# A change to a kernel

A Trainium2 kernel in Tile. Each change is traced through the code before it is run; then its result is given, and at the end why.

## The inputs

From the reference program:

~~~python
kernel_name = 'mk_gps_d4_gnn_r8_b511d7'
~~~

The reference program's inputs, by name, type and shape:

~~~text
x: float32 [512, 768]
src: int32 [8704]
dst: int32 [8704]
edge_attr_256: float32 [8704, 256]
edge_type_3: int32 [8704]
edge_type_4: int32 [8704]
L0_gnn_Wn: float32 [768, 768]
L0_gnn_bn: float32 [768]
L0_gnn_We: float32 [768, 256]
L0_gnn_be: float32 [768]
L0_gnn_W1: float32 [3, 768, 1536]
L0_gnn_b1: float32 [3, 768]
L0_gnn_ln_g: float32 [3, 768]
L0_gnn_ln_b: float32 [3, 768]
L0_gnn_W2: float32 [3, 768, 768]
L0_gnn_b2: float32 [3, 768]
L0_gnn_Wqkv: float32 [2304, 768]
L0_gnn_bqkv: float32 [2304]
L0_gnn_Wo: float32 [768, 768]
L0_gnn_bo: float32 [768]
L0_mix_qkv_w: float32 [2304, 768]
L0_mix_qkv_b: float32 [2304]
L0_mix_proj_w: float32 [768, 768]
L0_mix_proj_b: float32 [768]
L0_mix_rf: float32 [256, 96]
L0_ffn_Ws: float32 [768, 8]
L0_ffn_bs: float32 [8]
L0_ffn_W1: float32 [8, 768, 384]
L0_ffn_b1: float32 [8, 384]
L0_ffn_W2: float32 [8, 384, 768]
L0_ffn_b2: float32 [8, 768]
L1_gnn_W1: float32 [3, 768, 768]
L1_gnn_q1: float32 [768, 4]
L1_gnn_k1: float32 [768, 4]
L1_gnn_b1: float32 [768]
L1_gnn_W2: float32 [3, 768, 768]
L1_gnn_q2: float32 [768, 1]
L1_gnn_k2: float32 [768, 1]
L1_gnn_b2: float32 [768]
L1_mix_W_qkv: float32 [768, 2304]
L1_mix_W_proj: float32 [768, 768]
L1_mix_b_proj: float32 [768]
L1_mix_gamma: float32 [768]
L1_mix_beta: float32 [768]
L1_mix_random_features: float32 [256, 64]
L1_ffn_in_weight: float32 [384, 768]
L1_ffn_in_bias: float32 [384]
L1_ffn_out_weight: float32 [384, 768]
L2_gnn_W1: float32 [4, 768, 768]
L2_gnn_root1: float32 [768, 768]
L2_gnn_b1: float32 [768]
L2_gnn_W2: float32 [4, 768, 768]
L2_gnn_root2: float32 [768, 768]
L2_gnn_b2: float32 [768]
L2_gnn_W3: float32 [4, 768, 768]
L2_gnn_root3: float32 [768, 768]
L2_gnn_b3: float32 [768]
L2_mix_w_qkv: float32 [768, 2304]
L2_mix_w_proj: float32 [768, 768]
L2_mix_b_proj: float32 [768]
L2_ffn_Wg: float32 [768, 8]
L2_ffn_W1: float32 [8, 768, 384]
L2_ffn_b1: float32 [8, 384]
L2_ffn_W2: float32 [8, 384, 768]
L2_ffn_b2: float32 [8, 768]
L3_gnn_W_fc: float32 [64, 64]
L3_gnn_attn_l: float32 [12, 64]
L3_gnn_attn_r: float32 [12, 64]
L3_gnn_W_res: float32 [64, 64]
L3_mix_w_qkv: float32 [768, 2304]
L3_mix_w_proj: float32 [768, 768]
L3_mix_b_proj: float32 [768]
L3_ffn_gate_weight: float32 [16, 768]
L3_ffn_Wg: float32 [16, 3072, 768]
L3_ffn_Wu: float32 [16, 3072, 768]
L3_ffn_Wd: float32 [16, 768, 3072]
L3_ffn_Ws_g: float32 [1536, 768]
L3_ffn_Ws_u: float32 [1536, 768]
L3_ffn_Ws_d: float32 [768, 1536]
~~~

## The kernel

This version passes the check below. Parts that the changes do not touch are left out, as marked.

~~~python
from contextlib import ExitStack, nullcontext
import numpy as np
import concourse.bass as bass
import concourse.tile as tile
from concourse import mybir
from concourse._compat import with_exitstack
from concourse.masks import make_identity
F32 = mybir.dt.float32
BF16 = mybir.dt.bfloat16
F32R = mybir.dt.float32r
I16 = mybir.dt.int16
I32 = mybir.dt.int32
U8 = mybir.dt.uint8
AF = mybir.ActivationFunctionType
OP = mybir.AluOpType
# ... lines 16 to 18 left out
P = 128
N = 512
NT = N // P
D = 768
KC = D // P
# ... lines 24 to 34 left out
TIMES = 4096.0
# ... lines 36 to 49 left out
def _packed(w):
    m = w.shape[1] // HW
    w = w.reshape(w.shape[0], m, 4, 96)
    whole, cut = w[:, :, :3], w[:, :, 3].reshape(-1, m, 3, 32)
# ... lines 54 to 139 left out
    at, off = {}, 0
    for n, m in cols.items():
        at[n] = (off, m.shape[1])
# ... lines 143 to 145 left out
class Net:
    def __init__(self, ctx, tc, dram, at, out):
        self.tc, self.nc, self.d, self.at, self.out = tc, tc.nc, dram, at, out
        nc = self.nc
        self.cw = ExitStack()
        edge = self.cw.enter_context(tc.tile_pool(name="edge", bufs=1, side="right"))
        self.edge = edge.tile([P, 120], F32, name="edge")
        self.wp = self.cw.enter_context(tc.tile_pool(name="wp", bufs=6, side="right"))
        self.keep = ctx.enter_context(tc.tile_pool(name="keep", bufs=1))
        self.small = ctx.enter_context(tc.tile_pool(name="small", bufs=4))
        self.cr = ExitStack()
        self.rowp = self.cr.enter_context(tc.tile_pool(name="rowp", bufs=2, side="right"))
# ... lines 158 to 178 left out
        self.ones = keep.tile([P, P], F32, name="ones")
# ... lines 180 to 205 left out
    def ps(self):
        return self.pp.tile([P, 512], F32, tag="ps", name="ps")
# ... lines 208 to 217 left out
    def w(self, ap, pool=None):
# ... lines 219 to 221 left out
        if self.gate is not None:
# ... lines 223 to 228 left out
    def wk(self, ap, pool=None):
        return self.w(ap, pool).rearrange("p (k n) -> p k n", k=KC)
    def wr(self, ap, pool=None):
        return self.w(ap, pool).rearrange("p (k n) -> p k n", k=3)
    def row(self, ap, n=D, parts=1):
        t = self.rowp.tile([8, D], F32, tag="row", name="row")
        self.nc.gpsimd.dma_start(t[:parts, :n], ap)
        return t
    def bias(self, ap, n=D):
        t = self.row(ap, n)
        mid = self.rowp.tile([1, D], BF16, name="mid", bufs=1)
# ... lines 240 to 243 left out
    def parts(self, out, row, rest, mid, copies, sub):
        n = row.shape[0]
        copies[0](out[:n], row)
        sub(rest, row, out[:n])
        copies[1](mid, rest)
        sub(out[64 : 64 + n], rest, mid)
# ... lines 250 to 256 left out
        t = pool.tile([P, D], F32, name=name)
        self.nc.gpsimd.dma_start(t, bass.AP(tensor=ap.tensor, offset=ap.offset, ap=[[0, P], [1, D]]))
        return t
    def fm(self, blocks, xT, done, nbs=None):
        for nb in range(blocks.shape[0]) if nbs is None else nbs:
            ws = [self.wk(blocks[nb, kb]) for kb in range(blocks.shape[1])]
            for f in range(3):
# ... lines 264 to 269 stand in the diff
            for t in range(NT):
                p = self.ps()
                pairs = [(xT[k][:, t * P : (t + 1) * P], ws[k // KC][:, k % KC, :]) for k in range(len(xT))]
                if bias is not None:
                    o = nb * HW - bias_at
                    pairs.append((self.spread(0), bias[:, o : o + HW]))
                self.acc(p[:, :HW], pairs)
                done(t, nb, p[:, :HW])
    def acc(self, out, pairs):
        for n, (a, b) in enumerate(pairs):
            i = self.nc.tensor.matmul(out, a, b, start=n == 0, stop=n == len(pairs) - 1)
        return i
    def narrow(self, w, xs):
        p = self.ps()
        for k in range(KC):
            g = 32 * (k % 4)
            self.nc.tensor.matmul(p[g : g + 32], w[:, k, :], xs[k], start=k < 4, stop=k + 4 >= KC)
# ... lines 287 to 299 left out
    def to_fm(self, x, out):
        ps = [self.ps() for _ in range(KC)]
# ... lines 302 to 306 left out
    def to_fm_last(self, x, out):
        nc, cut = self.nc, (NT - 1) * P
        ps = [self.ps() for _ in range(KC)]
# ... lines 310 to 312 left out
        for f in (0, 1, 3, 4):
            i = nc.scalar.copy(out[:, f, :cut], ps[f][:, :cut])
        with self.tc.issue_after(self.scaled):
            for f in (2, 5):
                nc.vector.tensor_copy(out[:, f, :cut], ps[f][:, :cut])
        for f in range(0, KC, 3):
# ... lines 319 to 321 left out
            at = out[:, f : f + 3, cut:], p[:, :HW].rearrange("p (k n) -> p k n", k=3)
            if f:
                nc.vector.tensor_copy(*at)
            else:
                with self.tc.issue_after(i.ins):
                    i = nc.scalar.copy(*at)
        return i.ins
    def to_tm(self, xT, done):
        for t in range(NT):
            for nb in range(2):
# ... lines 332 to 334 left out
                done(t, nb, p[:, :HW])
# ... lines 336 to 350 left out
        self.scaled = nc.vector.tensor_scalar(out[:, t, :], x[:, t, :], mv[:, 0:1], r, OP.subtract, OP.mult).ins
    def add_x(self, t, nb, p):
        xs = self.x[:, t, nb * HW : (nb + 1) * HW]
# ... lines 354 to 360 left out
        add = one.tile([P, EJ], F32, name="add")
# ... lines 362 to 368 left out
    def counts(self, AT, EFT, meanwhile, then):
# ... lines 370 to 374 left out
        with ExitStack() as c:
# ... lines 376 to 388 left out
            top, total, check, high, bad = (self.edge[:, a:b] for a, b in ((0, 8), (8, 18), (18, 22), (22, 23), (23, 27)))
            nc.gpsimd.memset(total[:, 9:10], 0.0)
            def turned(t, acc):
# ... lines 392 to 401 left out
            def digits(k):
                A = AT[:, k, :]
                held = [whole[:, n, k, :].bitcast(U8).rearrange("p (n b) -> p b n", b=4)[:, :3, :] for n in range(2)]
                S = dg.tile([P, 4, N], F32, name="S", bufs=1)
                nc.scalar.copy(S[:, :3, :], held[0])
                R = dg.tile([P, 3, N], BF16, name="R", bufs=1)
# ... lines 408 to 475 left out
    def counts_any(self, AT, EFT):
        nc, tc = self.nc, self.tc
        with ExitStack() as c:
# ... lines 479 to 488 left out
            def finish(h, t, n, a1, b1, a0, b0):
# ... lines 490 to 498 left out
                R = res.tile([P, 3, N], I16, name="R")
# ... lines 500 to 554 left out
    def degrees(self, c0, after, AT, EFT):
# ... lines 556 to 567 left out
        for f in range(KC):
            p = self.ps()
            self.acc(p, [(we[:, k, f * P : (f + 1) * P], EFT[:, k, :]) for k in range(2)])
            nc.vector.scalar_tensor_tensor(EFP[:, f, :], deg, self.col("g0_be", f), p, OP.mult, OP.add)
        return EFP
    def mix0(self, xnT, checked):
        nc, tc, d = self.nc, self.tc, self.d
        scale = 96 ** -0.5
        xs = self.chunks(xnT)
        with ExitStack() as outer, ExitStack() as c:
            attn = outer.enter_context(tc.tile_pool(name="m0_attn", bufs=1)).tile([P, NT, D], F32, name="attn")
            one = c.enter_context(tc.tile_pool(name="m0_one", bufs=1))
            two = c.enter_context(tc.tile_pool(name="m0_two", bufs=2))
# ... lines 581 to 590 left out
            with tc.issue_after(self.after):
                bv = self.bias(d["m0_bv"])
            self.tm(d["m0_wqkv"], xs, put_v, bv, nbs=(4, 5), bias_at=2 * D)
            checked()
            for g in range(2):
# ... lines 596 to 598 left out
                for s, b in ((0, "m0_bq"), (1, "m0_bk")):
                    self.heads(d["m0_wqkv"][2 * s + g, 0], xs, qk[:96, s], b, g, scale)
                    sq = []
                    for h in range(4):
                        sq.append(two.tile([96, N], F32, name="sq", bufs=4))
# ... lines 604 to 609 left out
                for h in range(4):
                    hh = g * 4 + h
                    fk = two.tile([P, NT, 256], F32, name="fk")
                    for u in range(2):
# ... lines 614 to 617 left out
                        nc.scalar.activation(fk[:, 2 * u : 2 * u + 2, :], p.rearrange("p (t m) -> p t m", t=2), AF.Exp)
                    fq = two.tile([P, 2, N], F32, name="fq")
                    for m in range(2):
                        p = self.ps()
                        self.acc(p, [(rf[:, m * P : (m + 1) * P], qk[:, 0, h, :])])
                        nc.scalar.activation(fq[:, m, :], p, AF.Exp)
# ... lines 624 to 639 left out
                    nc.vector.reciprocal(r, r)
                    nc.vector.tensor_mul(attn[:, :, hh * 96 : (hh + 1) * 96], p[:, :, :96],
                                         r.to_broadcast([P, NT, 96]))
            c.close()
            with tc.issue_after(self.after):
                self.project(outer, attn, "m0")
    def heads(self, block, xs, out, b, g, scale):
        w = self.wk(block)
        for i in range(3):
            p = self.ps()
            self.acc(p, [(w[:, k, i * P : (i + 1) * P], xs[k]) for k in range(KC)])
# ... lines 651 to 658 stand in the diff
        nc, tc, d = self.nc, self.tc, self.d
        with ExitStack() as c:
            one = c.enter_context(tc.tile_pool(name="g0_one", bufs=1))
            nodes = one.tile([P, NT, D], F32, name="nodes")
            def put_nodes(t, nb, p):
                self.copy(nodes[:, t, nb * HW : (nb + 1) * HW], p)
            self.fm(d["g0_wn"], self.chunks(xnT),
                    lambda f, p: nc.vector.tensor_scalar(nodesT[:, f, :], p, self.col("g0_bn", f), None, OP.add))
            self.to_tm(nodesT, put_nodes)
            with tc.tile_pool(name="g0_l", bufs=1) as lp:
                for l in range(3):
# ... lines 670 to 680 left out
                    for f in range(KC):
# ... lines 682 to 684 left out
                        nc.scalar.activation(hT[:, f, :], p, AF.Relu, bias=self.col("g0_lb", l * KC + f),
                                             scale=self.col("g0_lg", l * KC + f))
                    self.fm(d["g0_w2"][l], self.chunks(hT),
# ... lines 688 to 691 left out
    def attention0(self, nodesT):
        nc, tc, d = self.nc, self.tc, self.d
        ns = self.chunks(nodesT)
        with ExitStack() as c:
            att = c.enter_context(tc.tile_pool(name="g0_att", bufs=1))
            two = c.enter_context(tc.tile_pool(name="g0_two", bufs=2))
            self.padded(self.wq1, 1, 4)
            masks = self.masks(c.enter_context(tc.tile_pool(name="mk", bufs=2)))
            v = att.tile([P, NT, D], F32, name="v")
            aT = att.tile([P, KC, N], F32, name="aT")
            self.tm(d["g0_wqkv"], ns, lambda t, nb, p: self.copy(v[:, t, (nb - 4) * HW : (nb - 3) * HW], p),
                    self.bias(d["g0_bv"]), nbs=(4, 5), bias_at=2 * D)
            for g in range(2):
                qk = att.tile([96, 2, 4, N], F32, name="qk")
                for s, b, scale in ((0, "g0_bq", 96 ** -0.5), (1, "g0_bk", 1.0)):
                    self.heads(d["g0_wqkv"][2 * s + g, 0], ns, qk[:, s], b, g, scale)
                for h in range(4):
# ... lines 709 to 711 left out
                    for t in range(NT):
# ... lines 713 to 716 left out
                        nc.scalar.activation(pr[:, t, :], p, AF.Exp, bias=m, accum_out=s)
                        nc.vector.reciprocal(s, s)
                        nc.vector.tensor_scalar(pr[:, t, :], pr[:, t, :], s, None, OP.mult)
                    for _ in range(2):
                        next(masks)
# ... lines 722 to 729 left out
                    if h < 3:
                        self.copy(aT[:96, 3 * g + h, :], p[:96])
                    else:
                        for i in range(3):
                            self.copy(aT[96:, 3 * g + i, :], p[32 * i : 32 * i + 32])
            self.tm(d["g0_wo"], self.chunks(aT), self.add_x, self.bias(d["g0_bo"]))
    def moe(self, f, act, xn, xnT, wg, bs=None, fill=None, later=None):
        nc, tc, d = self.nc, self.tc, self.d
        E, NA, NB = 8, 9, NT + 7
        with ExitStack() as c:
            one = c.enter_context(tc.tile_pool(name=f + "_one", bufs=1))
            two = c.enter_context(tc.tile_pool(name=f + "_two", bufs=2))
# ... lines 742 to 747 left out
            xs = self.chunks(xnT)
# ... lines 749 to 789 left out
            end = one.tile([P, E], F32, name="end")
# ... lines 791 to 800 left out
            at = one.tile([P, NT, E], F32, name="at")
# ... lines 802 to 813 left out
            slot = one.tile([P, NT], I32, name="slot")
# ... lines 815 to 879 left out
            def gather(i):
                xb = two.tile([P, D], F32, name="xb", bufs=3)
                return xb, nc.gpsimd.indirect_dma_start(
                    out=xb, out_offset=None, in_=there, in_offset=bass.IndirectOffsetOnAxis(ap=who[:, i : i + 1], axis=0))
# ... lines 884 to 891 left out
            def turned(xb):
# ... lines 893 to 934 left out
            for i in range(NA - 1):
# ... lines 936 to 940 left out
                after = send(pick, W2, i + 1)
# ... lines 942 to 954 left out
            for t in range(NT):
                ys.append(two.tile([P, D], F32, name="yb", bufs=NT))
# ... lines 957 to 976 left out
            held = None
            def end():
                t, mv, r = held
                turn(V.reciprocal, r, r)
                turn(V.scalar_tensor_tensor, mv[:, 0:1], mv[:, 0:1], -1.0, r, OP.mult, OP.mult)
                nc.scalar.activation(xn[:, t, :], self.x[:, t, :], AF.Identity, bias=mv[:, 0:1], scale=r)
            for t in range(NT):
# ... lines 984 to 998 left out
                held = t, mv, r
            end()
    def masks(self, mp):
        nc = self.nc
        self.M16 = self.dp.tile([4, P, NT, N], BF16, name="M16")
        for r in range(4):
            C = mp.tile([P, NT, N], I16, name="C")
# ... lines 1006 to 1011 left out
                p = self.pp.tile([P, 2 * N], BF16, tag="ps", name="ps")
# ... lines 1013 to 1019 left out
    def edge_softmax(self, c, qk, qk3, R, H, name):
        nc = self.nc
        one = c.enter_context(self.tc.tile_pool(name=name + "_es1", bufs=1))
        two = c.enter_context(self.tc.tile_pool(name=name + "_es2", bufs=2))
        q, k = qk[:, :, :, :H], qk[:, :, :, H:]
        top = one.tile([P, NT, R, H], F32, name="top")
# ... lines 1026 to 1038 left out
        def ready():
# ... lines 1040 to 1057 left out
    def edge_rows(self, one, two, q, k, k2, top, rows, mid, R, H):
        nc = self.nc
        low = one.tile([P, NT, R, H], F32, name="low")
# ... lines 1061 to 1081 left out
        rest = two.tile([P, N], F32, name="e0")
        self.parts(rows, p[:n], rest[:n], mid, self.copies, nc.vector.tensor_sub)
    def mix1(self, aT, xnT):
        nc, tc, d = self.nc, self.tc, self.d
        xs = self.chunks(xnT)
        with ExitStack() as c:
            one = c.enter_context(tc.tile_pool(name="m1_one", bufs=1))
            two = c.enter_context(tc.tile_pool(name="m1_two", bufs=2))
# ... lines 1090 to 1095 left out
            attn = one.tile([P, NT, D], F32, name="attn")
# ... lines 1097 to 1143 left out
        one = c.enter_context(self.tc.tile_pool(name="m1_end", bufs=1, side="right"))
        ga = self.bcast(one, d["m1_ga"], "ga")
        be = self.bcast(one, d["m1_be"], "be")
# ... lines 1147 to 1193 left out
    def rgat(self, xT, l, H, V, C, done, between=None):
        nc, tc, d = self.nc, self.tc, self.d
        F, J = D // H, 6 * H
        with ExitStack() as c:
# ... lines 1198 to 1204 left out
            mp = c.enter_context(tc.tile_pool(name=f"g1_{l}m", bufs=2))
            masks = []
            for r in range(3):
                masks.append(mp.tile([P, NT, N], BF16, name="mask"))
                nc.gpsimd.dma_start(masks[r], self.M16[r])
            most, ready, head, mid = self.edge_softmax(c, qk, qk3, 3, H, f"g1_{l}")
# ... lines 1211 to 1243 left out
            if H > 1:
                for h in range(H):
                    out = [self.ps()[:, : 2 * (F + 1)].rearrange("p (a f) -> p a f", a=2) for _ in range(2)]
                    for n in range(3 * NT):
                        _, r, s, w = made.pop(0)
# ... lines 1249 to 1255 left out
                    for u in range(2):
# ... lines 1257 to 1259 left out
                        for a in range(2):
                            done(2 * u + a, h * F, out[u][:, a, :F], z[:, a, :])
            else:
                parts = [(HW, D + 1), (0, HW)]
                for ts in ((0, 1), (2, 3)):
                    out = {(t, i): self.ps() for t in ts for i in range(2)}
                    for n, (_, r, s, w) in enumerate(made):
# ... lines 1267 to 1270 left out
                    for t in ts:
                        z = self.small.tile([P, 1], F32, name="z")
                        nc.vector.tensor_scalar(z, out[t, 0][:, HW : HW + 1], 1e-16, None, OP.add)
                        nc.vector.reciprocal(z, z)
                        for i, (a, b) in enumerate(parts):
                            done(t, a, out[t, i][:, : min(b, D) - a], z)
    def gnn1(self, V1, xnT):
        nc, tc, d = self.nc, self.tc, self.d
        with ExitStack() as c:
            one = c.enter_context(tc.tile_pool(name="g1_one", bufs=1))
            C = one.tile([P, NT, 3, N], I16, name="C")
            for t in range(NT):
                nc.gpsimd.dma_start(C[:, t], self.R16[t])
# ... lines 1284 to 1286 left out
            def turned(fs):
# ... lines 1288 to 1292 left out
            def between(i, n):
                if n == 6 and i:
                    turned(((0,), (1, 2), (3,))[i - 1])
            def put(t, o, p, z):
                at = slice(o, o + p.shape[1])
                nc.vector.scalar_tensor_tensor(h[:, t, at], p, z, b1[:, at], OP.mult, OP.add)
                if t % 2:
# ... lines 1300 to 1302 left out
                    nc.scalar.activation(ex, ex, AF.Exp)
                    nc.vector.scalar_tensor_tensor(h[:, ts, at], ex, -1.0, h[:, ts, at], OP.add, OP.max)
            in_parts, turn2 = self.fold(self.padded(one.tile([P, KC, 32], F32, name="wq"), 2, 1), 2, 1)
            with tc.tile_pool(name="g1_ex", bufs=2) as self.elu:
                self.rgat(xnT, 1, 4, V1, C, put, between)
            V2 = one.tile([P, KC, 32], F32, name="V2")
            nc.gpsimd.memset(V2, 0.0)
            with tc.tile_pool(name="g1_vt", bufs=1) as temp:
# ... lines 1311 to 1313 left out
                turned((4, 5))
# ... lines 1315 to 1318 left out
            def put2(t, o, p, z):
                xs = self.x[:, t, o : o + p.shape[1]]
                nc.vector.scalar_tensor_tensor(xs, p, z, xs, OP.mult, OP.add)
            self.rgat(hT, 2, 1, V2, C, put2)
    def ffn1(self):
        nc, tc, d = self.nc, self.tc, self.d
        with tc.tile_pool(name="f1", bufs=1) as one:
            xn = one.tile([P, NT, D], F32, name="xn")
            xnT = one.tile([P, KC, N], F32, name="xnT")
            self.norm(self.x, xn)
            self.to_fm(xn, xnT)
            w1, w2 = self.wk(d["f1_w1"]), self.wr(d["f1_w2"])
            hT = one.tile([P, 3, N], F32, name="hT")
            for f in range(3):
                p = self.ps()
                self.acc(p, [(w1[:, k, f * P : (f + 1) * P], xnT[:, k, :]) for k in range(KC)])
                nc.scalar.activation(hT[:, f, :], p, AF.Gelu, bias=self.col("f1_b1", f))
            for t in range(NT):
                for nb in range(2):
                    p = self.ps()
# ... lines 1339 to 1350 stand in the diff
            nc.gpsimd.memset(v[:, :, :, P : P + 1], 1.0)
            attn = one.tile([P, NT, D], F32, name="attn")
            def elu1(out, p):
                n = p.shape[1]
                e = two.tile([P, N], F32, name="e")
# ... lines 1356 to 1365 stand in the diff
                p = self.ps()
                self.acc(p[:, : P + 1], [(k[:, t, f * P : (f + 1) * P], v[:, t, f, :]) for t in range(NT)])
                for a in range(2):
                    rows = slice(64 * a, 64 * a + 64)
                    self.copy(kv[rows, f, rows], p[rows, rows])
                    self.copy(kv[rows, f, P + a : P + a + 1], p[rows, P : P + 1])
            for t in range(NT):
                for f in range(KC):
                    p = self.ps()
                    self.acc(p[:, : P + 2], [(qT[:, f, t * P : (t + 1) * P], kv[:, f, :])])
                    z = self.small.tile([P, 2, 1], F32, name="z2")
# ... lines 1377 to 1390 stand in the diff
        top, low, dif = (out[:, i] for i in range(3))
        w = w[:, :, f * P : (f + 1) * P]
        self.cut(top, w)
# ... lines 1394 to 1399 stand in the diff
                p = self.ps()
# ... lines 1401 to 1412 stand in the diff
            for t in range(NT):
                nc.gpsimd.dma_start(C[:, t], self.S32[t])
            nc.scalar.copy(ones, self.ones)
            sums = xn.rearrange("p t d -> p (t d)").rearrange("p (f n) -> p f n", f=KC)
            def split(t, nb, v):
# ... lines 1418 to 1455 stand in the diff
                            nc.tensor.matmul(outs[o], w[:, i, k], ops[:, i, k, :], start=n == 0 and i + k == 0,
                                             stop=n == 4 and i + k == KC)
                    def rest(o, w):
                        p = self.ps()
                        self.acc(p, [(w[:, 2, k], ops[:, 2, k, :]) for k in range(KC)])
                        if n:
                            nc.vector.scalar_tensor_tensor(sums[:, o, :], p, -1.0 / TIMES, sums[:, o, :], OP.mult, OP.add)
                        else:
                            nc.vector.tensor_scalar(sums[:, o, :], p, -1.0 / TIMES, None, OP.mult)
                        if n == 4:
                            nc.vector.scalar_tensor_tensor(sums[:, o, :], outs[o], 1.0 + 1.0 / TIMES, sums[:, o, :], OP.mult, OP.add)
                            nc.scalar.activation(xnT[:, o, :], sums[:, o, :], AF.Relu if l < 2 else AF.Identity,
                                                 bias=self.col(f"g2_b{l + 1}", o))
                    first = [(0, k) for k in range(KC - 1)] + [(1, k) for k in range(KC - 2)]
                    last = [(0, KC - 1), (1, KC - 2), (1, KC - 1)]
                    for os in ((0, 1), (2,), (3,), (4,), (5,)):
                        ws = []
                        for _ in os:
                            ready.append(next(slices, None))
                            ws.append(ready.pop(0))
                        for pairs in (first, last):
                            for o, w in zip(os, ws):
# ... lines 1478 to 1503 stand in the diff
                    product(r + 1)
                if l < 2:
                    self.to_tm_halves(xnT, split)
                else:
                    self.to_tm(xnT, self.add_x)
    def gnn2_any(self, xn, xnT):
        nc, tc, d = self.nc, self.tc, self.d
        with ExitStack() as c:
            one = c.enter_context(tc.tile_pool(name="g2_one", bufs=1))
            two = c.enter_context(tc.tile_pool(name="g2_two", bufs=2))
            C = one.tile([P, NT, 4, N], F32, name="C")
            for t in range(NT):
                nc.gpsimd.dma_start(C[:, t], self.S32[t])
            inv = one.tile([P, 4, N], F32, name="inv")
            h, hT = xn, xnT
            for l in range(3):
                outs = [self.ps() for _ in range(KC)]
                def product(blocks, xT, first, last):
                    for nb in range(2):
                        w = self.wk(blocks[nb, 0])
                        for f in range(3):
                            for k in range(KC):
# ... lines 1526 to 1532 stand in the diff
                        self.acc(p, [(h[:, t, at], C[:, t, r, :]) for t in range(NT)])
                        nc.vector.tensor_mul(aT[:, f, :], inv[:, r, :], p)
                    return aT
                product(d[f"g2_r{l + 1}"], hT, True, False)
                if l == 0:
                    for r in range(4):
                        p = self.ps()
# ... lines 1540 to 1550 stand in the diff
                                         bias=self.col(f"g2_b{l + 1}", f))
                hT = new
                if l == 2:
                    self.to_tm(hT, self.add_x)
                else:
                    self.to_tm(hT, lambda t, nb, p: self.copy(h[:, t, nb * HW : (nb + 1) * HW], p))
    def last_two(self, xn, xnT, out, V):
        nc, tc, d = self.nc, self.tc, self.d
        there = self.dp.tile([N, D], F32, name="f3_there")
        xs = self.chunks(xnT)
        with ExitStack() as c:
            one = c.enter_context(tc.tile_pool(name="m3_one", bufs=1))
            two = c.enter_context(tc.tile_pool(name="m3_two", bufs=2))
            self.to_fm(xn, xnT)
            beside = self.gnn3(c, xnT, V)
            next(beside)
# ... lines 1567 to 1571 left out
            def put(f, p):
# ... lines 1573 to 1579 left out
                for _ in range(2):
                    next(beside, None)
            self.fm(d["m3_wqkv"], xs, put, nbs=(0, 1, 2, 3))
            nc.scalar.activation(rn, s[:, 1], AF.Sqrt)
            nc.vector.reciprocal(rn, rn)
# ... lines 1585 to 1587 left out
            nc.vector.reciprocal(f0, f0)
            nc.vector.tensor_mul(f0, f0, rn[:, 0])
            for f in range(KC):
                q, k = qk[:, 0, f, :], qk[:, 1, f, :]
                nc.scalar.activation(k, k, AF.Copy, scale=rn[:, 1, f : f + 1])
                nc.vector.scalar_tensor_tensor(q, q, f0[:, f : f + 1], k, OP.mult, OP.mult)
                nc.gpsimd.tensor_mul(q, q, k)
            self.fm(d["m3_wqkv"], xs, put, nbs=(4, 5))
            ws = [self.wk(d["m3_wp"][nb, 0]) for nb in range(2)]
            bias = self.bias(d["m3_bp"])
            ready = []
            for t in range(NT):
                for nb in range(2):
# ... lines 1601 to 1604 left out
                    for _ in range(2):
                        over = next(beside, True)
                if over:
                    while len(ready) <= t:
                        u = len(ready)
                        self.norm1(self.x, out, u)
                        nc.gpsimd.dma_start(there[u * P : (u + 1) * P, :], out[:, u, :])
                        ready.append(t)
            assert over
        return there
    def fold3(self, one):
        nc, d = self.nc, self.d
        H = 12
# ... lines 1618 to 1632 left out
    def gnn3(self, c, xnT, V):
        nc, tc, d = self.nc, self.tc, self.d
        H, E = 12, 64
        one = c.enter_context(tc.tile_pool(name="g3_one", bufs=1))
        two = c.enter_context(tc.tile_pool(name="g3_two", bufs=2))
        C = one.tile([P, NT, 1, N], I16, name="C")
# ... lines 1639 to 1654 left out
        most, ready, head, mid = self.edge_softmax(c, qk, qk3, 1, H, "g3")
# ... lines 1656 to 1673 left out
        for _ in ready():
            yield
            yield
        def gather(h, w):
            p = self.ps()
            for t in range(NT):
                self.acc(p[:, t * 65 : (t + 1) * 65],
                         [(w[s][:, t * P : (t + 1) * P], ft[:, s, h, :]) for s in range(NT)])
            p = p[:, : NT * 65].rearrange("p (t d) -> p t d", t=NT)
            z = self.small.tile([P, NT, 1], F32, name="z3")
            nc.vector.tensor_scalar(z, p[:, :, 64:65], 0.5, None, OP.max)
            nc.vector.reciprocal(z, z)
            ag = two.tile([P, NT, E], F32, name="ag")
            nc.vector.tensor_mul(ag, p[:, :, :64], z.to_broadcast([P, NT, 64]))
            at = slice(h * E, (h + 1) * E)
            nc.gpsimd.tensor_add(ag, ag, res[:, :, at])
            return at, ag
        def add(at, ag):
            xs = self.x[:, :, at]
            nc.vector.scalar_tensor_tensor(xs, ag, 0.0, xs, OP.max, OP.add)
        held, sums = None, None
        for h in range(H):
# ... lines 1696 to 1703 left out
            held = ws
        after = gather(H - 1, held)
# ... lines 1706 to 1708 left out
    def ffn3(self, xnT, gate, there, turned):
        nc, tc, d = self.nc, self.tc, self.d
        NX, CAP = 16, 64
        with ExitStack() as c:
            late = c.enter_context(tc.tile_pool(name="f3_late", bufs=2))
            two = c.enter_context(tc.tile_pool(name="f3_two", bufs=2))
# ... lines 1715 to 1731 left out
            above = one.tile([P, NT, NX], F32, name="above")
            counted = one.tile([P, 2, NT, 3], F32, name="counted")
            nc.gpsimd.memset(counted, 0.0)
            before = one.tile([P, P], BF16, name="before")
            nc.gpsimd.tensor_scalar(before, io, self.me, None, OP.is_lt)
            side = two.tile([P, 7 * P], BF16, tag="os", name="side", bufs=1)
# ... lines 1738 to 1747 left out
            low = one.tile([P, NT, 2], F32, name="low")
# ... lines 1749 to 1809 left out
            def way(q):
                oh = chosen[q][0]
                os = two.tile([P, NT, 2, CAP], F32, tag="os", name="os", bufs=1)
# ... lines 1813 to 1899 left out
            rest = pieces[4:]
            for k, piece in enumerate(rest):
                beside[k * 60 // len(rest)] += piece
            last, _ = first_ranks()
# ... lines 1904 to 1908 left out
            with tc.issue_after(last.ins):
                last = shared(0, 1, lambda: fetch(0))
            with tc.issue_after(last.ins):
# ... lines 1912 to 1914 left out
            held = up(*steps[0], up_w(*steps[0]))
            for i, (q, n) in enumerate(steps):
# ... lines 1917 to 1922 left out
                after = up(*steps[i + 1], ws) if i + 1 < len(steps) else None
                down(q, n, held, wd, po)
                held = after
# ... lines 1926 to 1932 left out
ALL = ("counts", "mix0", "gnn0", "ffn0", "mix1", "gnn1", "ffn1", "mix2", "gnn2", "ffn2", "mix3", "gnn3", "ffn3")
@with_exitstack
def tile_net(ctx, tc, dram, at, out, only=ALL):
    net = Net(ctx, tc, dram, at, out)
    nc = tc.nc
    def normed(pool):
        xn = pool.tile([P, NT, D], F32, name="xn")
        xnT = pool.tile([P, KC, N], F32, name="xnT")
        net.norm(net.x, xn)
        net.to_fm(xn, xnT)
        return xn, xnT
    with ExitStack() as ck, ExitStack() as c0:
# ... lines 1945 to 1948 left out
        with tc.tile_pool(name="L0", bufs=1) as pool:
            right = ExitStack()
            xn = right.enter_context(tc.tile_pool(name="L0n", bufs=1, side="right")).tile([P, NT, D], F32, name="xn")
            xnT = pool.tile([P, KC, N], F32, name="xnT")
            def meanwhile():
                net.constants()
                net.norm(net.x, xn)
            checked = net.counts(AT, EFT, meanwhile, lambda: net.to_fm(xn, xnT))
            right.close()
            nodesT = ck.enter_context(tc.tile_pool(name="L0k", bufs=1, side="right")).tile([P, KC, N], F32, name="nodesT")
            if "mix0" in only:
                net.mix0(xnT, checked)
            if "gnn0" in only:
                with tc.If(net.wrong > 0):
                    net.counts_any(AT, EFT)
                with ExitStack() as e:
                    net.gnn0(nodesT, xnT, AT, net.degrees(e, g0_t, AT, EFT))
        c0.close()
        if "gnn0" in only:
            net.attention0(nodesT)
    with tc.tile_pool(name="L1", bufs=1) as pool, ExitStack() as keep:
        right = keep.enter_context(tc.tile_pool(name="L1n", bufs=1, side="right"))
        xn = right.tile([P, NT, D], F32, name="xn")
        xnT = pool.tile([P, KC, N], F32, name="xnT")
        in_parts, turn = net.fold(net.wq1, 1, 4)
        vt, part = in_parts(right)
        net.moe("f0", AF.Gelu, xn, xnT, net.gate_of(right, "f0_wg"), "f0_bs", fill=part)
        right = keep.enter_context(tc.tile_pool(name="L1a", bufs=1, side="right"))
        aT = right.tile([P, KC, N], F32, name="aT")
        V1 = pool.tile([P, KC, 32], F32, name="V1")
        nc.gpsimd.memset(V1, 0.0)
        net.to_fm(xn, xnT)
        turn(V1, vt)
        net.mix1(aT, xnT)
        with ExitStack() as e:
            net.mix1_end(e, xn, aT)
        keep.close()
        net.gnn1(V1, xnT)
    if "ffn1" in only:
# ... lines 1988 to 1997 stand in the diff
        with tc.tile_pool(name="f3_n", bufs=1) as p2:
            xn = p2.tile([P, NT, D], F32, name="xn")
            V, folded = net.fold3(p2)
            net.moe("f2", AF.Silu, xn, xnT, net.gate_of(p2, "f2_wg"), later=folded)
            there = net.last_two(xn, xnT, xn, V)
            turned = net.to_fm_last(xn, xnT)
        net.ffn3(xnT, gate, there, turned)
def build(arrays, at, only=ALL):
# ... lines 2006 to 2008 left out
    for name, a in arrays.items():
        maps[f"in_{name}_dram"] = a
        dram[name] = nc.dram_tensor(f"in_{name}_dram", a.shape, mybir.dt.from_np(a.dtype), kind="ExternalInput").ap()
# ... lines 2012 to 2017 left out
    arrays, at = _layout({k: np.asarray(v) for k, v in inputs.items()})
# ... lines 2019 to 2021 left out
~~~

## The check

Each version is built for the chip and then run in the instruction-level simulator with its race detector on. The run must end, and the outputs must be finite and agree with the reference within bounds. A version can fail by a data race, a semaphore race, a deadlock, NaN or inf, wrong values, a read of memory that it has not written, or a refusal by the build. The simulator fills memory that was never written with NaN and refuses most reads of bytes that still belong to an earlier tile. Tile gives a tile its slot at its first write; tiles of one tag take their slots in the order in which the code first writes them, while other ready work may be reordered; a deadlock over slots is found when the kernel is built.

## Change 1, to the kernel above

~~~diff
--- before.py
+++ after.py
@@ -264,6 +264,17 @@
                 p = self.ps()
                 self.acc(p, [(ws[k // KC][:, k % KC, f * P : (f + 1) * P], xT[k]) for k in range(len(xT))])
                 done(nb * 3 + f, p)
+    def fm3(self, blocks, ops, done, nbs, pool):
+        for nb in nbs:
+            w = self.wk(blocks[nb, 0])
+            for f in range(3):
+                w3 = self.thirds(w, f)
+                p, q = self.ps(), self.ps()
+                self.acc(p, [(w3[:, i, k], ops[:, i, k, :]) for i in range(2) for k in range(KC)])
+                self.acc(q, [(w3[:, 2, k], ops[:, 2, k, :]) for k in range(KC)])
+                rest = pool.tile([P, N], F32, name="rest")
+                self.nc.scalar.activation(rest, q, AF.Copy, scale=-1.0 / TIMES)
+                done(nb * 3 + f, p, rest)
     def tm(self, blocks, xT, done, bias=None, nbs=None, bias_at=0):
         for nb in range(blocks.shape[0]) if nbs is None else nbs:
             ws = [self.wk(blocks[nb, kb]) for kb in range(blocks.shape[1])]
@@ -651,8 +662,9 @@
             bias = self.col(b, 3 * g + i)
             for to, at in ((out[:, i, :], slice(0, 96)), (out[32 * i : 32 * i + 32, 3, :], slice(96, P))):
                 self.nc.vector.tensor_scalar(to, p[at], bias[at], scale, OP.add, OP.mult)
-    def project(self, c, attn, m, done=None):
-        aT = c.enter_context(self.tc.tile_pool(name=m + "_aT", bufs=1)).tile([P, KC, N], F32, name="aT")
+    def project(self, c, attn, m, done=None, aT=None):
+        if aT is None:
+            aT = c.enter_context(self.tc.tile_pool(name=m + "_aT", bufs=1)).tile([P, KC, N], F32, name="aT")
         self.to_fm(attn, aT)
         self.tm(self.d[m + "_wp"], self.chunks(aT), done or self.add_x, self.bias(self.d[m + "_bp"]))
     def gnn0(self, nodesT, xnT, AT, EFP):
@@ -1339,12 +1351,12 @@
                     self.acc(p[:, :HW], [(hT[:, k, t * P : (t + 1) * P], w2[:, k, nb * HW : (nb + 1) * HW])
                                          for k in range(3)])
                     self.add_x(t, nb, p[:, :HW])
-    def mix2(self, xnT):
+    def mix2(self, xnT, ops):
         nc, tc, d = self.nc, self.tc, self.d
         xs = self.chunks(xnT)
         with ExitStack() as c:
             one = c.enter_context(tc.tile_pool(name="m2_one", bufs=1))
-            two = c.enter_context(tc.tile_pool(name="m2_two", bufs=3))
+            two = c.enter_context(tc.tile_pool(name="m2_two", bufs=2))
             qT = one.tile([P, KC, N], F32, name="qT")
             k = one.tile([P, NT, D], F32, name="k")
             v = one.tile([P, NT, KC, P + 1], F32, name="v")
@@ -1356,10 +1368,17 @@
                 nc.vector.tensor_scalar(e[:, :n], p, 0.0, None, OP.min)
                 nc.scalar.activation(e[:, :n], e[:, :n], AF.Exp)
                 nc.vector.scalar_tensor_tensor(out, p, 0.0, e[:, :n], OP.max, OP.add)
-            self.fm(d["m2_wqkv"], xs, lambda f, p: elu1(qT[:, f, :], p), nbs=(0, 1))
+            self.operands(ops, lambda k: (xnT[:, k, :], self.rest(), None))
             self.tm(d["m2_wqkv"], xs, lambda t, nb, p: elu1(k[:, t, (nb - 2) * HW : (nb - 1) * HW], p), nbs=(2, 3))
             self.tm(d["m2_wqkv"], xs, lambda t, nb, p: self.copy(
                 v[:, t, (nb - 4) * 3 : (nb - 3) * 3, :P], p.rearrange("p (f d) -> p f d", f=3)), nbs=(4, 5))
+            def put_q(f, p, q):
+                e = two.tile([P, N], F32, name="e")
+                nc.vector.scalar_tensor_tensor(qT[:, f, :], p, 1.0 + 1.0 / TIMES, q, OP.mult, OP.add)
+                nc.vector.tensor_scalar(e, qT[:, f, :], 0.0, None, OP.min)
+                nc.scalar.activation(e, e, AF.Exp)
+                nc.vector.scalar_tensor_tensor(qT[:, f, :], qT[:, f, :], 0.0, e, OP.max, OP.add)
+            self.fm3(d["m2_wqkv"], ops, put_q, (0, 1), two)
             kv = one.tile([P, KC, P + 2], F32, name="kv")
             nc.gpsimd.memset(kv, 0.0)
             for f in range(KC):
@@ -1377,14 +1396,33 @@
                     nc.vector.reciprocal(z.rearrange("p a b -> p (a b)"), p[:, P : P + 2])
                     nc.vector.tensor_mul(attn[:, t, f * P : (f + 1) * P].rearrange("p (a d) -> p a d", a=2),
                                          p[:, :P].rearrange("p (a d) -> p a d", a=2), z.to_broadcast([P, 2, 64]))
-            self.project(c, attn, "m2")
-    def gnn2(self, xn, xnT):
+            self.project(c, attn, "m2", aT=k.rearrange("p t d -> p (t d)").rearrange("p (f n) -> p f n", f=KC))
+    def gnn2(self, xn, xnT, ops):
+        slices = self.sliced(0)
+        ready = [next(slices) for _ in range(2)]
         with self.tc.If(self.wrong > 0) as cmp:
             self.gnn2_any(xn, xnT)
         with cmp.Else():
-            self.gnn2_small(xn, xnT)
+            self.gnn2_small(xn, xnT, ops, slices, ready)
     def cut(self, top, x):
         return self.nc.scalar.activation(top, x, AF.Copy, scale=CUT).ins
+    def operands(self, ops, source):
+        nc, tc, begun = self.nc, self.tc, []
+        for k in range(KC + 2):
+            if k < KC:
+                v, low, turned = source(k)
+                i = self.cut(ops[:, 0, k, :], v)
+                nc.gpsimd.tensor_sub(low, v, ops[:, 0, k, :].bitcast(F32))
+                begun.append((low, i))
+            if k > 1:
+                top, x, dif = (ops[:, i, k - 2, :] for i in range(3))
+                with tc.issue_after(begun[min(k - 1, KC - 1)][1]):
+                    nc.scalar.activation(x, begun[k - 2][0], AF.Copy, scale=TIMES)
+                with tc.issue_after(turned) if turned else nullcontext():
+                    nc.vector.tensor_sub(dif, top.bitcast(F32), x.bitcast(F32))
+        return turned
+    def rest(self):
+        return self.rowp.tile([P, N], F32, tag="row", name="low")
     def thirds(self, w, f):
         nc = self.nc
         out = self.wp.tile([P, 3, KC, P], F32R, tag="w", name="w3")
@@ -1394,6 +1432,17 @@
         nc.vector.tensor_sub(low, w, top.bitcast(F32))
         nc.vector.scalar_tensor_tensor(dif, low.bitcast(F32), -TIMES, top.bitcast(F32), OP.mult, OP.add)
         return out
+    def sliced(self, l):
+        d = self.d
+        blocks = [(b, nb) for b in [d[f"g2_r{l + 1}"]] + [d[f"g2_w{l + 1}"][r] for r in range(4)] for nb in range(2)]
+        w = self.wk(blocks[0][0][0, 0])
+        for i in range(len(blocks)):
+            for f in range(3):
+                yield self.thirds(w, f)
+                if f == 0 and i + 1 < len(blocks):
+                    b, nb = blocks[i + 1]
+                    after = self.wk(b[nb, 0])
+            w = after
     def to_tm_halves(self, xT, done):
         for nb in range(2):
             for t in range(NT):
@@ -1401,12 +1450,11 @@
                 for f in range(3):
                     self.tr(p[:, f * P : (f + 1) * P], xT[:, nb * 3 + f, t * P : (t + 1) * P])
                 done(t, nb, p[:, :HW])
-    def gnn2_small(self, xn, xnT):
+    def gnn2_small(self, xn, xnT, ops, slices, ready):
         nc, tc, d = self.nc, self.tc, self.d
         with ExitStack() as c:
             one = c.enter_context(tc.tile_pool(name="g2_one", bufs=1))
             C = one.tile([P, NT, 4, N], F32R, name="C")
-            ops = one.tile([P, 3, KC, N], F32R, name="ops")
             inv = one.tile([P, 4, N], F32, name="inv")
             parts = one.tile([P, NT, 2, D], F32R, name="parts")
             ones = one.tile([P, P], F32R, name="onesr")
@@ -1418,38 +1466,11 @@
                 at = slice(nb * HW, (nb + 1) * HW)
                 nc.scalar.copy(parts[:, t, 0, at], v)
                 nc.vector.tensor_sub(parts[:, t, 1, at], v, parts[:, t, 0, at].bitcast(F32))
-            def begin(k, v, low):
-                i = self.cut(ops[:, 0, k, :], v)
-                nc.gpsimd.tensor_sub(low, v, ops[:, 0, k, :].bitcast(F32))
-                return k, low, i
-            def end(k, low, scaled, turned):
-                with tc.issue_after(scaled):
-                    nc.scalar.activation(ops[:, 1, k, :], low, AF.Copy, scale=TIMES)
-                with tc.issue_after(turned) if turned else nullcontext():
-                    nc.vector.tensor_sub(ops[:, 2, k, :], ops[:, 0, k, :].bitcast(F32), ops[:, 1, k, :].bitcast(F32))
-            def operands(source):
-                begun = []
-                for k in range(KC + 2):
-                    if k < KC:
-                        v, low, turned = source(k)
-                        begun.append(begin(k, v, low))
-                    if k > 1:
-                        end(*begun[k - 2][:2], begun[min(k - 1, KC - 1)][2], turned)
-                return turned
             for l in range(3):
-                blocks = [(b, nb) for b in [d[f"g2_r{l + 1}"]] + [d[f"g2_w{l + 1}"][r] for r in range(4)] for nb in range(2)]
                 outs = [self.ps() for _ in range(KC)]
-                def sliced():
-                    w = self.wk(blocks[0][0][0, 0])
-                    for i in range(len(blocks)):
-                        for f in range(3):
-                            yield self.thirds(w, f)
-                            if f == 0 and i + 1 < len(blocks):
-                                b, nb = blocks[i + 1]
-                                after = self.wk(b[nb, 0])
-                        w = after
-                slices = sliced()
-                ready = [next(slices) for _ in range(2)]
+                if l:
+                    slices = self.sliced(l)
+                    ready = [next(slices) for _ in range(2)]
                 def product(n):
                     def part(o, w, pairs):
                         for i, k in pairs:
@@ -1478,26 +1499,28 @@
                                 part(o, w, pairs)
                         for o, w in zip(os, ws):
                             rest(o, w)
-                operands(lambda k: (xnT[:, k, :], self.rowp.tile([P, N], F32, tag="row", name="low"), None))
+                        if l + n == 0 and os[0] in (3, 4):
+                            for r in range(os[0] * 2 - 6, os[0] * 2 - 4):
+                                p = self.ps()
+                                self.acc(p, [(ones, C[:, t, r, :]) for t in range(NT)])
+                                nc.vector.tensor_scalar(inv[:, r, :], p, 1.0, None, OP.max)
+                                if r == 0:
+                                    nc.vector.reciprocal(inv[:, r, :], inv[:, r, :])
+                if l:
+                    self.operands(ops, lambda k: (xnT[:, k, :], self.rest(), None))
                 if l == 0:
                     for t in range(NT):
                         for nb in range(2):
                             split(t, nb, xn[:, t, nb * HW : (nb + 1) * HW])
                 product(0)
-                if l == 0:
-                    for r in range(4):
-                        p = self.ps()
-                        self.acc(p, [(ones, C[:, t, r, :]) for t in range(NT)])
-                        nc.vector.tensor_scalar(inv[:, r, :], p, 1.0, None, OP.max)
-                    nc.vector.reciprocal(inv[:, 0, :], inv[:, 0, :])
                 for r in range(4):
                     def gathered(f):
                         p = self.ps()
                         at = slice(f * P, (f + 1) * P)
                         self.acc(p, [(parts[:, t, i, at], C[:, t, r, :]) for t in range(NT) for i in range(2)])
-                        v = self.rowp.tile([P, N], F32, tag="row", name="v")
+                        v = self.rest()
                         return v, v, nc.vector.tensor_mul(v, inv[:, r, :], p).ins
-                    turned = operands(gathered)
+                    turned = self.operands(ops, gathered)
                     if l == 0 and r < 3:
                         with tc.issue_after(turned):
                             nc.vector.reciprocal(inv[:, r + 1, :], inv[:, r + 1, :])
@@ -1526,7 +1549,7 @@
                                 nc.tensor.matmul(outs[nb * 3 + f], w[:, k, f * P : (f + 1) * P], xT[:, k, :],
                                                  start=first and k == 0, stop=last and k == KC - 1)
                 def gather(r):
-                    aT = two.tile([P, KC, N], F32, name="aT")
+                    aT = two.tile([P, KC, N], F32, name="aT", bufs=1)
                     for f in range(KC):
                         p = self.ps()
                         at = slice(f * P, (f + 1) * P)
@@ -1540,11 +1563,8 @@
                         self.acc(p, [(self.ones, C[:, t, r, :]) for t in range(NT)])
                         nc.vector.tensor_scalar(inv[:, r, :], p, 1.0, None, OP.max)
                         nc.vector.reciprocal(inv[:, r, :], inv[:, r, :])
-                held = gather(0)
                 for r in range(4):
-                    after = gather(r + 1) if r < 3 else None
-                    product(d[f"g2_w{l + 1}"][r], held, False, r == 3)
-                    held = after
+                    product(d[f"g2_w{l + 1}"][r], gather(r), False, r == 3)
                 new = two.tile([P, KC, N], F32, name="new", bufs=1)
                 for f in range(KC):
                     nc.scalar.activation(new[:, f, :], outs[f], AF.Relu if l < 2 else AF.Identity,
@@ -1988,10 +2008,11 @@
         net.ffn1()
     with tc.tile_pool(name="L2", bufs=1) as pool:
         xn, xnT = normed(pool)
+        ops = pool.tile([P, 3, KC, N], F32R, name="ops")
         if "mix2" in only:
-            net.mix2(xnT)
+            net.mix2(xnT, ops)
         if "gnn2" in only:
-            net.gnn2(xn, xnT)
+            net.gnn2(xn, xnT, ops)
     with tc.tile_pool(name="f3_x", bufs=1) as last:
         xnT = last.tile([P, KC, N], F32, name="xnT")
         gate = net.gate_of(last, "f3_gw")
~~~

### Trace

1. Hunks in order.
- `fm3` new: two `ps` tiles, `w3` from `thirds` (tag "w", 6 slots), tile `rest`.
- `project` accepts `aT`.
- `mix2` takes `ops`; `m2_two` goes from 3 to 2 bufs.
- `mix2`: `operands` fills `ops`; q comes from `fm3` and `put_q`.
- `aT` becomes a view of `k`; `gnn2` pulls two slices before `tc.If`; `operands` and `rest` become methods.
- `sliced(l)` becomes a method.
- `ops` leaves `g2_one`.
- Layer 0 of `gnn2_small` uses the outer `slices`, `ready`.
- The `inv` sums move into `product(0)`; `operands` is skipped for l = 0.
- `gnn2_any`: `aT` bufs=1, no look-ahead.
- `ops` [128, 3, 6, 512] F32R is allocated in `L2`.

2. Space, bytes per partition. Before, `mix2` held xn 12288 + xnT 12288 + qT 12288 + k 12288 + v 4·6·129·4 = 12384 + attn 12288 + kv 3120 + e 3·2048 + aT 12288, about 95.4 KB. Now: + ops 36864, + rest 4096, − 2048 (e), − 12288 (aT): about 122 KB. `gnn2_small` holds xn + xnT 24576, ops 36864, C 32768, inv 8192, parts 24576, ones 512 = 127488, the same before and after. So `mix2` stays about 5.5 KB under a peak that fits beside the same long-lived pools. `gnn2_any`: before 24576 + 32768 + 8192 + 24576 (aT twice) + 12288 = 102400; now + 36864 − 12288 = 126976, 512 bytes below 127488. It fits if the arms do not add up; they did not fit added before (102912 more than either budget allows beside `wp`, 6 × 9216).

3. `operands` in `mix2`, tag "row", `rowp` bufs=2. k=0: cut, `tensor_sub(low0)` in slot A. k=1: low1 in slot B. k=2: cut 2, then `tensor_sub(low2)` needs slot A, released by `activation(x, begun[0][0], ...)`. That activation waits only on low0 and on cut `begun[1][1]`, so no cycle. k=5: low5 waits on the activation for 3, held behind cut 4. k=6, 7: `min(k - 1, 5)` = 5, and indices 4 and 5 finish. All of `ops[:, 0..2, 0..5]` is written before `fm3` reads it. GpSimd touches only SBUF here: `low`, `xnT`, `ops`.

4. Who writes `ops` for layer 0 of `gnn2_small`? `if l:` skips `operands`, so `product(0)` reads what `mix2` wrote from the same `xnT`. `project` now writes the view of `k` and `self.x`; no printed line of `mix2` writes `xnT`. `ops` lives in `L2`, which spans both calls, and `ALL` contains "mix2". The contents are right.

5. `fm3` arithmetic. In `thirds`: top = T, low = L = w − T, dif = T − 4096·L. In `ops`: t, 4096·l, t − 4096·l. With c = 4096: p = T·t + c·L·l; q = T·t − c·T·l − c·L·t + c²·L·l. `put_q` forms p(1 + 1/c) − q/c = T·t + T·l + L·t + L·l + (c·L·l − c·L·l) = (T+L)(t+l). Correct. The scale is −1/TIMES in `rest`, and the add is `OP.add`. The epilogue max(x,0) + exp(min(x,0)) equals `elu1`. `done(nb * 3 + f)` covers qT 0..5. `blocks[nb, 0]` suffices as KC = 6 is one block.

6. `fm3` operands. `scalar_tensor_tensor(qT, p, c, q)` has one PSUM input, since `q` there is the SBUF tile `rest`; the Trainium skill, "PSUM — Partial Sum Buffer", allows VectorE one tensor input from PSUM. p and q are two live tiles, hence two banks, each with `start=n == 0`. Tag "w": w0, three w3, w1, three w3; at most w and its slices are live, and each w3 is released by its 18 matmuls. Six slots suffice.

7. The view of `k`: 4·768 = 6·512 = 3072 floats. The last readers of `k` are the kv matmuls; `to_fm` writes through the same tile, so Tile orders the overwrite, and `attn` depends on kv anyway. Closed.

8. `inv` placement. `os[0]` = 3 gives r in range(0, 2), 4 gives range(2, 4). All four rows get the max; row 0 its reciprocal; rows 1..3 get theirs at `l == 0 and r < 3`. PSUM: 6 `outs` live plus transients; the new p is read by one `tensor_scalar` and freed, as is the p of `rest`. Two banks of 8 rotate.

9. `gnn2_any` with `aT` bufs=1: `gather(r + 1)` is written after `product(r)`; its `tensor_mul` waits for those matmuls, which need nothing later. Its gather matmuls hold at most two banks until then. No cycle.

10. Tiles across the `If`. Before the block, tag "w" gets W0, S0 (first `next`), then W1 (`after`, at f == 0) and S1 (second `next`). Their last readers: S0, S1 in `product(0)`, W0 in the third `thirds`, W1 in the next three; all in the `Else` arm. These four hold 4 of 6 slots on entry to either arm.

11. `If` arm: do two free slots suffice? `product` takes `w = self.wk(blocks[nb, 0])`, one at a time, each released by 18 matmuls that depend only on `xT` or `aT`. Two slots rotate without a cycle, provided the four held tiles merely stay held.

12. `Else` arm: when are the four released? Group (0, 1): `next` gives S2 (slot 5), S3 (slot 6), then W2 and S4. W2 and S4 are first written after S3 and need two more slots. If W0 is released after S2 and S0/S1 after their matmuls, the rotation proceeds as in the old loop. If a tile first written outside the block is released only once the block ends, the arm has two slots: S2, S3. `ready` then holds S2.. ; S2 is consumed in group (2,), S3 in (3,), and W2 takes one slot for three slices, with S4 onward through one slot. Order of first writes: S3, W2, S4, S5. W2 takes S2's slot, S4 takes S3's, S5 follows S4, S6 follows S5, then W3 (written after S6) takes S6's slot while W2 still awaits S7 and S8: both slots are held by W2 and W3, S7 has none. That is a slot deadlock found at build.

13. Which case holds? An `If` is scheduled as a discrete unit, and a release depends on all accessors of the tile. A tile born outside and read in one arm only cannot be freed inside that arm without leaving the other arm's slot state different. The builder's code is not printed, so this is likely, not certain. `ops`, `xn`, `xnT` also cross, but they live to the end of `L2` and need no early release.

14. Weighing. Arithmetic, indices, PSUM use and space close (steps 2 to 9), with space in `gnn2_any` tight. The open place is the four rotating "w" tiles carried into the conditional: with them held, step 12 ends at S7 without a slot. The forecast is a deadlock over slots of tag "w" at build; a pass follows if they are released inside the arm.

Verdict before the run: it deadlocks (chance of passing: 45 in 100).

### Result

The version deadlocked.

~~~text
DeadlockException: Deadlock detected!
Tile w3_12479 (needed by I-12480, InstActivation from kernel.py::1408) is waiting for a slot of tag 'w' of pool 'wp' (bufs=6); all of that tag's slots are held by w3_11040, w3_11046, w_11038, w_11044, w_12378, w_12477.
If the tiles on a line above must be live at the same time, raise bufs= for their tag or give some of them another tag.
  line 2040, in kernel: nc, maps = build(arrays, at)
  line 2034, in build: with tile.TileContext(nc) as tc:
~~~

## Trying a fix

Step 12 found it: w_11038, w3_11040, w_11044 and w3_11046 are W0, S0, W1 and S1, pulled before the `If` and still held. w_12378 and w_12477 match W2 and W3, which leaves w3_12479, its S7, no slot. The second early pull is the excess.

~~~diff
--- before.py
+++ after.py
@@ -1400,5 +1400,5 @@
     def gnn2(self, xn, xnT, ops):
         slices = self.sliced(0)
-        ready = [next(slices) for _ in range(2)]
+        ready = [next(slices)]
         with self.tc.If(self.wrong > 0) as cmp:
             self.gnn2_any(xn, xnT)
@@ -1472,4 +1472,6 @@
                     slices = self.sliced(l)
                     ready = [next(slices) for _ in range(2)]
+                else:
+                    ready.append(next(slices))
                 def product(n):
                     def part(o, w, pairs):
~~~

Only W0 and S0 now cross the `If`, so four of the six slots rotate inside the arm. The generator needs at most two live blocks, and two slots remain for slices, whose matmuls need no later slice. `ready` again holds two before `product(0)`, so the order of slices is unchanged. The risks are a fault that the deadlock hid, in values, races or the tight space of `gnn2_any`, and left-out lines that tie these tiles together. Chance of passing: 82 in 100.

The patched version passed the check.

The run confirms that one pull before `tc.If` leaves room enough. Two pulls deadlocked in the run of change 1, so with this order of slices one whole pull is the most that fits. The patched version was not run on a chip. The patch cures the fault for the check. It gives up the early pull of slice 1, and with it the early load of block 1. "Only W0 and S0 now cross the `If`" holds for tag "w" alone: `ops`, `xn` and `xnT` cross too.

## Why change 1 failed

The rule comes from the message: a tile first written before `tc.If` and last read inside an arm keeps its slot while that arm is scheduled.

In the passing kernel the generator `sliced` began inside the `Else` arm, so no tile of tag "w" that it wrote crossed into the block, and all six slots rotated there with the same look-ahead.

On a chip. The build stops while the instructions are being ordered, so no program exists and nothing reaches a chip.

The trace in hindsight. Step 12 decided it. Its words "Group (0, 1): `next` gives S2 … then W2 and S4" misplace one pull: that group calls `next` twice, and W2 and S4 come with group `(2,)`. Step 2's "102912 more than either budget allows" is false: 102912 is what `g2_one` of `gnn2_small` held before (127488 − 24576), not an excess.

Step 13 rested on a guess about the unprinted builder; the message settles that the four tiles stay held. The patched version keeps the layouts of step 2 and passes, so its space doubt is closed.

To carry over. When a prefetch into a rotating tag is hoisted above `tc.If` and its readers stay in an arm, subtract those tiles from `bufs` and rerun each arm's order of first writes with the slots that remain, counting any look-ahead load that is written before the earlier block's last readers.
